# A change to a kernel

A Trainium2 kernel in raw Bass. Each change is traced through the code before it is run; then its result is given, and at the end why.

## The inputs

From the reference program:

~~~python
kernel_name = 'mk_macaron_d1_jaxref_r4_24a286'
~~~

The reference program's inputs, by name, type and shape:

~~~text
L0_attn_x: float32 [2, 2048, 256]
L0_attn_Wq: float32 [256, 256]
L0_attn_bq: float32 [256]
L0_attn_Wk: float32 [256, 256]
L0_attn_bk: float32 [256]
L0_attn_Wv: float32 [256, 256]
L0_attn_bv: float32 [256]
L0_attn_Wo: float32 [256, 256]
L0_attn_bo: float32 [256]
L0_ffn_gate_w: float32 [16, 256]
L0_ffn_Wg: float32 [16, 512, 256]
L0_ffn_Wu: float32 [16, 512, 256]
L0_ffn_Wd: float32 [16, 256, 512]
L0_ffn_Ws_g: float32 [512, 256]
L0_ffn_Ws_u: float32 [512, 256]
L0_ffn_Ws_d: float32 [256, 512]
~~~

## The kernel

This version passes the check below. Parts that the changes do not touch are left out, as marked.

~~~python
import itertools
from contextlib import ExitStack
import numpy as np
B, S, D = 2, 2048, 256
N = B * S
P = 128
NT = N // P
TPB = S // P
NQ = NT // 4
E, F = 16, 512
CAP = S * 2 // E
H, HD = 16, 16
VW = HD + 1
DC = D // P
FC = F // P
ROW = D + E
WQ = 16
EPS = 1e-5
# ... lines 19 to 25 stand in the diff
COLUMNS_AT = (32 * 1024, 64 * 1024)
TURNED_EARLY = 3
# ... lines 28 to 33 left out
ROWS_RING = 4
# ... lines 35 to 38 left out
class Signal:
    def __init__(self, sem, by):
        self.sem, self.by, self.base, self.total = sem, by, 0, 0
    def part(self, ins, amount):
        ins.then_inc(self.sem, amount)
# ... lines 44 to 52 stand in the diff
        if n > 0:
            eng.wait_ge(*self.at(n))
class Steps:
    def __init__(self, sem, names):
        self.sem, self.names, self.K = sem, names, len(names)
        self.at = {n: k for k, n in enumerate(names)}
# ... lines 59 to 63 left out
    def wait(self, eng, name, i, d=0):
        v = self.value(name, i, d)
        if isinstance(v, int) and v <= 0:
            return
        eng.wait_ge(self.sem, v)
    def done(self, ins, name):
        assert self.names[self.next] == name, (self.names[self.next], name)
        self.next = (self.next + 1) % self.K
        ins.then_inc(self.sem, 1)
    def skip(self, eng, i, names):
        first = self.at[names[0]]
        v = i * self.K + first
        if v > 0:
            eng.wait_ge(self.sem, v)
# ... lines 78 to 80 left out
        eng.sem_inc(self.sem, len(names))
def passes(eng, n, body, tail=1):
# ... lines 83 to 92 left out
        self.mode, self.S, self.V, self.P, self.free = None, 0, 0, 0, 0
        self.exps, self.scored, self.valued, self.masked = [], [], [], []
        self.ended, self.begin = {}, None
        self.before, self.step = None, None
# ... lines 97 to 101 left out
        o.mode, o.S, o.V, o.P, o.free = self.mode, self.S, self.V, self.P, self.free
        o.exps, o.scored, o.valued, o.masked = list(self.exps), list(self.scored), list(self.valued), list(self.masked)
        o.ended = dict(self.ended)
        o.before, o.step = self, step
# ... lines 106 to 114 left out
        self.NU, self.NI = len(frees), len(source)
# ... lines 116 to 129 left out
        u, at = o.S, o.pe
# ... lines 131 to 147 left out
        at = max(o.pe, o.exps[self.source[i]] + self.FREED)
# ... lines 149 to 175 left out
        n.pe, n.mode, n.P, n.free = max(o.pe + self.DRAIN, o.bank[j % 2]) + self.PIECE, "P", k + 1, w
# ... lines 177 to 182 left out
        for _ in range(self.ring):
# ... lines 184 to 228 left out
class Program:
# ... lines 230 to 242 left out
        self.shift = dram("shift", [B * H, 2, S])
    def counter(self, name, by=1):
        if name not in self.signals:
            self.signals[name] = Signal(self.own.sem(name), by)
        return self.signals[name]
    def region(self, st, name, size):
        at = self.nc.sbuf_base + -self.nc.sbuf_base % 32
# ... lines 250 to 255 left out
    def scope(self):
        st = ExitStack()
        nc = self.nc
        tag = f"{nc.next_id()}_"
        st.sb = lambda name, shape, dt=self.f32: st.enter_context(nc.sbuf_tensor(tag + name, shape, dt))
        st.ps = lambda name, shape, dt=self.f32: st.enter_context(nc.psum_tensor(tag + name, shape, dt))
        st.sem = lambda name: st.enter_context(nc.semaphore(tag + name))
        st.steps = lambda name, names: Steps(st.sem(name), names)
        return st
    def head_rows(self, a, b):
        return self.qk[a].rearrange("(b n h) s -> b n h s", b=B, h=H)[b]
    def load_stack(self, eng, dst, a, b, head, sem):
        tab, ds = self.head_rows(a, b), self.bass.ds
        for lo, n in ((0, 2 * HD), (2 * HD, HD)) if a == 0 else ((0, HD), (HD, 2 * HD)):
            eng.dma_start(dst[lo:lo + n, :].bitcast(self.f32), tab[0:n, ds(head - b * H, 1), :]).then_inc(sem, 16)
    def product3(self, pe, out, w_hi, w_lo, x_hi, x_lo, start, stop):
        pe.matmul(out, w_hi, x_hi, start=start, stop=False)
        pe.matmul(out, w_hi, x_lo, start=False, stop=False)
        return pe.matmul(out, w_lo, x_hi, start=False, stop=stop)
    def load_constants(self, st):
        nc, ALU, ACT = self.nc, self.ALU, self.ACT
        warm = st.sb("warm", [1, 1])
        self.ident = st.sb("ident", [P, P])
        self.tri = st.sb("tri", [P, P], self.bf16)
        self.ones = st.sb("ones", [P, P], self.bf16)
# ... lines 281 to 291 left out
        self.bits = st.sb("bits", [P, NBITS], self.i32)
        self.powers = st.sb("powers", [P, NBITS])
# ... lines 294 to 300 stand in the diff
        self.first_x = nc.alloc_sbuf_tensor_at("first_x", [P, EARLY, 4, D], self.f32, offset=self.stage_at + XQ_AT)
        self.columns = [nc.alloc_sbuf_tensor_at(f"columns_ahead{h}", [P, NQ, DC, 4 * P], self.f32r, offset=self.stage_at + COLUMNS_AT[h])
                        for h in range(2)]
        self.xn_ahead = nc.alloc_sbuf_tensor_at("xn_ahead", [P, AHEAD, 4, D], self.f32, offset=self.stage_at)
        self.lead_w = [nc.alloc_sbuf_tensor_at(f"lead_w{h}", [P, DC, 3 * D], self.f32r, offset=self.stage_at + LEAD_AT + h * DC * 3 * D * 4)
# ... lines 306 to 311 stand in the diff
        self.raw_masks = nc.alloc_sbuf_tensor_at("raw_masks", [P, 2 * P], self.f32, offset=self.stage_at + RAW_AT)
        self.raw_gate = nc.alloc_sbuf_tensor_at("raw_gate", [P, DC, E], self.f32, offset=self.stage_at + RAW_AT + 2 * P * 4)
        self.same_raw = same_expert
        self.s_ident, self.s_masks, self.s_gate = self.own.sem("ident_in"), self.own.sem("masks_in"), self.own.sem("gate_in")
        self.s_const = self.own.sem("constants")
        s_eps = self.own.sem("eps")
        with nc.Block() as blk:
            @blk.sync
            def _(sp):
# ... lines 321 to 323 left out
                sp.dma_start(self.ident[:, :], self.ins["c_ident"]).then_inc(self.s_ident, 16)
# ... lines 325 to 328 left out
            def _(a):
# ... lines 330 to 332 left out
            def _(dve):
                dve.memset(self.eps[:, :], EPS).then_inc(s_eps, 1)
# ... lines 335 to 340 left out
    def make_constants(self, g):
        ALU, at = self.ALU, 3 * 2 * E
# ... lines 343 to 345 left out
        g.tensor_tensor(self.gate[:, :, at + E:at + 2 * E], self.raw_gate[:, :, :], self.gate[:, :, at:at + E].bitcast(self.f32),
                        ALU.subtract).then_inc(self.s_const, 1)
# ... lines 348 to 356 left out
    def ffn(self, x, out, first=0, ready=0, lead=False):
        nc, ALU, ACT, AX, bass = self.nc, self.ALU, self.ACT, self.AX, self.bass
        f32, f32r, bf16 = self.f32, self.f32r, self.bf16
        J, NI, W = NQ, NQ + E, 4 * P
# ... lines 361 to 363 left out
        KN = 6
        with self.scope() as t:
# ... lines 366 to 393 left out
            rows = routing_at("rows", [P, 4, P], f32)
# ... lines 395 to 397 left out
            st6, mv = t.sb("st6", [P, 2, 4, 6]), t.sb("mv", [P, 2, 4, 2])
            std, rstd, shift = (t.sb(n_, [P, 2, 4]) for n_ in ("std", "rstd", "shift"))
            mx = t.sb("mx", [P, NT])
            cand, either, drop = (t.sb(n_, [P, 1], self.i32) for n_ in ("cand", "either", "drop"))
            warm = t.sb("warm", [1, 1])
            ge, cnt = t.sb("ge", [P, 4 * P], bf16), t.sb("cnt", [P, 1], self.f16)
            pGU = t.ps("pGU", [P, 4, W])
            pD = t.ps("pD", [P, 2, 2, D])
            pX, pC = t.ps("pX", [P, W]), t.ps("pC", [P, W])
            spare = xr[:, :, :, :].rearrange("p k q w -> p k (q w)")
            mean = pC[:, 0:2 * 4 * 2].rearrange("p (k j w) -> p k j w", k=2, j=4) if lead else mv
            lg, dif, ex = (spare[:, k, o:o + NT * E].rearrange("p (t e) -> p t e", e=E)
                           for k, o in ((0, 0), (0, NT * E), (1, 0)))
            lgT = spare[:, 1, NT * E:NT * E + W]
            pL = lambda b: pD[:, b, :, :].rearrange("p r d -> p (r d)")
            by_tile = lambda b: (pX, pC)[b][:, :].rearrange("p (t h e) -> p t e h", h=2, e=E)
            pT = lambda q, c: pGU[:, 2 * ((q + 1 if ready else q) % 2) + c, :]
            pG, pU = (lambda b: pGU[:, b, :]), (lambda b: pGU[:, 2 + b, :])
# ... lines 416 to 418 left out
            kept = [sum(ring(q) == k for q in range(ready, J)) for k in range(KN)]
            def xq(q):
                return held(q) if ready else (self.first_x if q < first else xq_all)[:, q, :, :]
            def xn(q):
# ... lines 423 to 453 left out
            s_x = [sig(f"x{q}", 16) for q in range(J)]
# ... lines 455 to 462 left out
            s_LT, s_L, s_turned, s_T, s_G, s_U, s_D, s_tot, s_rpe = (sig("pe_" + n_) for n_ in
                ("LT", "L", "rows", "T", "G", "U", "D", "tot", "route"))
            s_std, s_xn, s_xh, s_ex, s_gelu, s_hh, s_wh = (sig("act_" + n_) for n_ in
                ("std", "xn", "xh", "ex", "gelu", "hh", "wh"))
            s_st6, s_mv, s_rstd, s_shift, s_xl, s_soft, s_rowed, s_mul, s_hl, s_ev, s_wl, s_wt, s_dif, s_cnt, s_v, s_go, s_hot, s_idx = (
# ... lines 468 to 698 left out
            def on_tensor(t_):
# ... lines 700 to 743 left out
                def gu(s, f, hook={}, h=None):
# ... lines 745 to 755 left out
                    for w, (ps, user, by) in enumerate(((pG, s_gelu, s_G), (pU, s_mul, s_U))):
                        user.wait(t_, n - 1)
                        for (k, cut), c in itertools.product(cuts, range(DC)):
                            cols = slice(f * P, (f + 1) * P)
# ... lines 760 to 770 left out
                def down(s, h, hook={}):
                    d = s - 2
                    if h == 0:
# ... lines 774 to 777 left out
                        else:
                            s_wl.wait(t_, 3 * newest(d) + 3)
# ... lines 780 to 782 left out
                    for q in (2 * h, 2 * h + 1):
                        for c in range(FC):
                            if lead and s == NI and q == 0:
                                t_.wait_ge(*s_hl.at(4 * d + c + 1))
                            m = rows_down(d, q, c, pD[:, q // 2, q % 2, :])
                            if (q, c) == (2 * h + 1, FC - 1):
# ... lines 789 to 806 stand in the diff
                    if c == FC - 1:
                        s_Dq.done(m)
                def last_item(s):
# ... lines 810 to 816 left out
                    t_.wait_ge(*s_hl.at(4 * d + FC))
                    s_wl.wait(t_, 3 * newest(d) + 3)
# ... lines 819 to 823 left out
                    t_.wait_ge(*s_hl.at(4 * d + 2 * FC - 1))
                    last_row(d, 2, range(FC - 1))
                    t_.wait_ge(*s_hl.at(4 * d + 2 * FC))
                    last_row(d, 2, range(FC - 1, FC))
                    last_row(d, 3, range(FC))
                def turn(item, c):
                    if c == 0:
                        s_rows[item % 2].wait(t_, (item - J) // 2 + 1)
                    if item > J:
                        s_xl.wait(t_, lowered(item - 1) + c + 1)
# ... lines 834 to 883 left out
                        gu(s, 2)
                        gu(s, 3)
# ... lines 886 to 894 stand in the diff
                    a.wait_ge(*s_mv.at(n + 1))
                    s_rstd.wait(a, n - 1)
                    s_std.done(a.activation(std[:, n % 2, :], mean[:, n % 2, :, 1], ACT.Sqrt, bias=self.eps[:, :]))
                def normalize(q):
                    n = q - ready
                    a.wait_ge(*s_shift.at(n + 1))
                    if ready:
                        s_LT.wait(a, ring(q) + 1 if ring(q) < AHEAD else 0)
                    elif q >= KN:
                        s_stored[q % KN].wait(a, 1)
                        s_LT.wait(a, q - KN + 1)
                    for j in range(4):
                        m = a.activation(xn(q)[:, j, :], xq(q)[:, j, :], ACT.Identity, bias=shift[:, n % 2, j:j + 1],
                                         scale=rstd[:, n % 2, j:j + 1])
                    s_xn.done(m)
                def columns(q):
                    a.wait_ge(*s_LT.at(q + 1))
                    for c in range(DC):
                        s_xh.done(a.activation(XT[0][:, q, c, :], pT(q, c), ACT.Copy))
# ... lines 914 to 936 left out
                def exps(b):
                    a.wait_ge(*s_dif.at(b + 1))
                    tiles = slice(b * TPB, (b + 1) * TPB)
                    s_ex.done(a.activation(ex[:, tiles, :], dif[:, tiles, :], ACT.Exp))
                def hidden(s, f, h=None):
                    gelu(s, f, h)
                    high(s, f, h)
                def gelu(s, f, h=None):
                    n, cut = number(s, f, h), piece_of(h)
                    a.wait_ge(*s_G.at(n + 1))
                    s_mul.wait(a, n - 1)
                    s_gelu.done(a.activation(gl[:, f % 2, cut], pG(f % 2)[:, cut], ACT.Gelu))
                def high(s, f, h=None):
                    i = s - 1
                    n, cut = number(s, f, h), piece_of(h)
                    a.wait_ge(*s_mul.at(n + 1))
                    if f == 0:
                        s_D.wait(a, 2 * (i - 1))
                    s_hh.done(a.activation(hT[0][:, i % 2, f, cut], hf[:, f % 2, cut], ACT.Copy))
# ... lines 956 to 997 left out
                for s in range(1, NI + 1):
# ... lines 999 to 1026 left out
                    if lead and s == NI:
                        s_D.wait(a, 2 * (NI - 1))
                        s_wl.wait(a, 3 * E)
                        self.counter("proj_w", 16).wait(a, 2)
                        s_wh.done(a.activation(self.lead_w[0][:, :, :], self.qkv_raw[:, :, :], ACT.Copy))
                    hidden(s, 1)
# ... lines 1033 to 1048 stand in the diff
                    if ready:
                        v.wait_ge(*self.added)
                    else:
                        v.wait_ge(*s_x[q].at(1))
                    s_mv.wait(v, n - 1)
                    for j in range(4):
                        m = v.bn_stats(st6[:, n % 2, j, :], xq(q)[:, j, :])
                    s_st6.done(m)
                    v.wait_ge(*s_st6.at(n + 1))
                    s_std.wait(v, n - 1)
                    s_shift.wait(v, n - 1)
                    self.settle(v)
                    for j in range(4):
                        m = v.bn_aggr(mean[:, n % 2, j, :], st6[:, n % 2, j, :])
                    s_mv.done(m)
                def scale(q):
                    n = q - ready
                    v.wait_ge(*s_std.at(n + 1))
                    s_xn.wait(v, n - 1)
                    s_rstd.done(v.reciprocal(rstd[:, n % 2, :], std[:, n % 2, :]))
                    v.wait_ge(*s_rstd.at(n + 1))
                    if lead:
                        s_shift.done(v.scalar_tensor_tensor(shift[:, n % 2, :], mean[:, n % 2, :, 0], -1.0, rstd[:, n % 2, :],
                                                            ALU.mult, ALU.mult))
                    else:
                        for j in range(4):
                            m = v.tensor_scalar(shift[:, n % 2, j:j + 1], mean[:, n % 2, j, 0:1], rstd[:, n % 2, j:j + 1], -1.0,
                                                ALU.mult, ALU.mult)
                        s_shift.done(m)
                def low_columns(q):
                    for c in range(DC):
                        v.wait_ge(*s_xh.at(2 * q + c + 1))
                        s_xl.done(v.tensor_tensor(XT[1][:, q, c, :], pT(q, c), XT[0][:, q, c, :].bitcast(f32), ALU.subtract))
# ... lines 1082 to 1088 left out
                def softmax_out(b):
# ... lines 1090 to 1094 left out
                    total = mx[:, ts].rearrange("p (t j) -> p j t", j=4).unsqueeze(3).to_broadcast([P, 4, 4, E])
# ... lines 1096 to 1159 left out
                def evacuate_last(d, rows=range(4)):
                    k = d % 2
                    s_sc[k].wait(v, (d - J) // 2)
                    s_wt.wait(v, d - J + 1)
                    for q in rows:
                        v.wait_ge(*s_Dq.at(q + 1))
                        s_evq.done(v.tensor_scalar(eo[:, k, q, :], own_bank(q), wt[:, k, q:q + 1], 0.5,
                                                   ALU.mult, ALU.mult))
# ... lines 1168 to 1191 left out
                def split(item, w):
                    s_wh.wait(v, 3 * (item - J) + w + 1)
                    split_lo(v, slot(item), w, s_wl)
# ... lines 1195 to 1225 stand in the diff
                    s_wl.done(v.tensor_tensor(self.lead_w[1][:, :, :], self.qkv_raw[:, :, :], self.lead_w[0][:, :, :].bitcast(f32),
# ... lines 1227 to 1232 stand in the diff
                    low_columns(TURNED_EARLY)
                    scale(J - 1)
# ... lines 1235 to 1255 left out
                for s in range(1, J + 1):
                    side(s, "b")
                    mul(s, 0)
                    if s == 1:
                        v.wait_ge(*s_turned.at(1))
                        s_rowed.done(v.tensor_copy(rows[:, :, :], pX[:, :].rearrange("p (j k) -> p j k", k=P)))
                        v.wait_ge(*s_rowed.at(1))
# ... lines 1263 to 1328 left out
            def on_gpsimd(g):
# ... lines 1330 to 1395 left out
                for d in range(J):
                    g.wait_ge(*s_ev.at(2 * (d + 1)))
                    s_so[d % 2].done(g.dma_start(ov[d], eo[:, d % 2, :, :]))
                    if d == J - 3:
                        g.wait_ge(*s_idx.at(1))
                        g.wait_ge(*s_scores.at(1))
                        for k in range(KN):
                            s_stored[k].wait(g, kept[k])
# ... lines 1404 to 1411 left out
    def projections(self, st, x):
        nc, ALU, ACT, bass, AX = self.nc, self.ALU, self.ACT, self.bass, self.AX
        f32, f32r, bf16, sig = self.f32, self.f32r, self.bf16, self.counter
        J, W, KS = NQ, 4 * P, ROWS_RING
        with self.scope() as t:
# ... lines 1417 to 1422 left out
            bias, minus_bias = t.sb("bias", [P, 4]), t.sb("minus_bias", [P, 4])
            head_of = t.sb("head_of", [P, 32], bf16)
            xq_ring = t.sb("xq", [P, 2, 4, D])
            xq = lambda q: xq_ring[:, q % 3 - 1, :, :] if q > 1 and q % 3 else self.lead_x[q % 3][:, :, :]
# ... lines 1427 to 1433 stand in the diff
            squares = t.sb("squares", [P, 6, W], bf16)
            norm, top = t.sb("norm", [P, J // 2]), t.sb("top", [P, 1])
            best, prod = t.sb("best", [1, 2]), t.sb("prod", [1, 1])
            zero, warm = self.sq_at("zero", [B * H, 512], f32), t.sb("warm", [1, 1])
            pX = t.ps("pX", [P, DC, W])
            pQ = t.ps("pQ", [P, 3, W])
# ... lines 1440 to 1446 stand in the diff
            s_late = [sig(f"proj_scattered{e}", 32) for e in range(2)]
            def scattered(eng):
                for k in range(2):
                    eng.wait_ge(*s_sent[k].at(0))
                    eng.wait_ge(*s_late[k].at(1))
            s_T, s_Q, s_V, s_N, s_tt = (sig("proj_pe_" + n_) for n_ in ("T", "Q", "V", "N", "top"))
            s_std, s_xn, s_xh, s_sq, s_hi, s_ve = (sig("proj_act_" + n_) for n_ in ("std", "xn", "xh", "sq", "hi", "v"))
            s_set, s_st6, s_mv, s_rstd, s_shift, s_xl, s_turn, s_norm, s_top, s_flag = (
# ... lines 1455 to 1465 left out
            def on_sync(sp):
                def load(q):
                    if q == 3:
                        s_T.wait(sp, 2)
                    else:
                        s_xn.wait(sp, q - 2)
# ... lines 1472 to 1474 left out
                def store(n):
# ... lines 1476 to 1482 left out
                    from_ = both[:, n % KS, :, :, :].rearrange("p h u w -> p (h u) w").bitcast(f32)
# ... lines 1484 to 1487 left out
                for q in range(J):
# ... lines 1489 to 1494 left out
                    for half_ in range(2):
# ... lines 1496 to 1502 left out
                        for hh, at in enumerate(REST_AFTER):
                            if at == (q, half_):
                                self.load_head(sp, 0, hh, slice(S // 2, S), self.s_rest)
# ... lines 1506 to 1515 stand in the diff
                    t_.wait_ge(*s_xl.at(2 * (q + 1)))
                    s_sq.wait(t_, n - 2)
                    s_turn.wait(t_, n - 2)
                    for c in range(DC):
# ... lines 1520 to 1535 stand in the diff
                        s_ve.wait(t_, 2 * (q - 1) + r + 1)
                        for j in range(2):
# ... lines 1538 to 1542 left out
                def norms(q):
                    t_.wait_ge(*s_sq.at(4 * (q + 1)))
                    s_norm.wait(t_, q // 2)
                    for a_ in range(2):
                        at = 64 * a_ + 32 * (q % 2)
# ... lines 1548 to 1564 stand in the diff
                        rows(2)
                    if q + 1 < J:
# ... lines 1567 to 1576 left out
                s_tt.done(t_.transpose(pN[0:1, 0:P], top[:, :], self.ident[:, :]))
                for _ in range(FILL):
# ... lines 1579 to 1589 stand in the diff
                                         scale=rstd[:, q % 2, j:j + 1])
                    s_xn.done(m)
                def columns(q):
                    s_V.wait(a, 2 * (q - 1))
                    for c in range(DC):
                        a.wait_ge(*s_T.at(2 * q + c + 1))
                        s_xh.done(a.activation(xT[0][:, q % 2, c, :], pX[:, c, :], ACT.Copy))
                def square(n):
                    a.wait_ge(*(s_Q if n == 4 * J - 1 else s_turn).at(n + 1))
# ... lines 1599 to 1601 left out
                def high(n):
                    a.wait_ge(*(s_y.at(n + 1) if n < 2 * J - 1 else s_last_y.at(1)))
                    self.s_rows[n % KS].wait(a, n // KS)
                    s_hi.done(a.activation(half[0][:, n % KS, :, :], turns[n % 3][:, 0:2, :], ACT.Copy))
                def value(q, halves=range(2)):
                    for r in halves:
                        a.wait_ge(*s_V.at(2 * q + r + 1))
                        dst = self.vres[:, 4 * q + 2 * r:4 * q + 2 * r + 2, 0:H * VW].rearrange("p t (h w) -> p t h w", w=VW)
                        a.wait_ge(*s_clear.at(2))
# ... lines 1611 to 1620 stand in the diff
                    if q >= 1:
                        high(2 * q - 1)
# ... lines 1623 to 1637 left out
                a.activation(warm[:, :], self.eps[0:1, :], ACT.Exp)
                value(J - 1, (1,))
# ... lines 1640 to 1665 stand in the diff
                    s_shift.done(m)
                def low_columns(q):
                    for c in range(DC):
                        v.wait_ge(*s_xh.at(2 * q + c + 1))
                        s_xl.done(v.tensor_tensor(xT[1][:, q % 2, c, :], pX[:, c, :], xT[0][:, q % 2, c, :].bitcast(f32), ALU.subtract))
                def rotate(n):
                    q, u, k = n // 4, n % 2, n // 2 % 3
                    v.wait_ge(*(s_sq.at(n) if n == 4 * J - 1 else s_Q.at(n + 1)))
# ... lines 1674 to 1691 left out
                    s_norm.done(v.tensor_reduce(norm[:, q // 2:q // 2 + 1], pN[:, :], AX.X, ALU.max))
                s_set.done(v.memset(head_of[:, :], 0.0))
# ... lines 1694 to 1702 stand in the diff
                for q in range(J):
                    rotate(4 * q)
# ... lines 1705 to 1737 left out
            def on_gpsimd(g):
# ... lines 1739 to 1756 left out
                def low(n):
                    g.wait_ge(*s_hi.at(n + 1))
                    s_lo.done(g.tensor_tensor(half[1][:, n % KS, :, :], turns[n % 3][:, 0:2, :],
                                              half[0][:, n % KS, :, :].bitcast(f32), ALU.subtract))
                for n in range(2 * J - 1):
                    turned(n)
                    if n == 0:
                        g.wait_ge(*s_xn.at(2))
                        s_clear.done(g.memset(self.sk[:, 0, :, :].bitcast(f32), 1.0))
                    if 1 <= n <= POOL_LOW:
                        low(n - 1)
        return {"sync": on_sync, "tensor": on_tensor, "scalar": on_scalar, "vector": on_vector, "gpsimd": on_gpsimd}
    def load_projection_weights(self, sp):
# ... lines 1770 to 1772 left out
    def exact_shift(self):
        nc, ALU, ACT, bass, AX = self.nc, self.ALU, self.ACT, self.bass, self.AX
        KR, NEG = 3 * HD, -1e30
        OFF = S - P
        with self.scope() as t:
# ... lines 1778 to 1780 left out
            ident = t.sb("ident", [P, P], self.bf16)
# ... lines 1782 to 1789 left out
            s_ld, s_st, s_go = self.own.sem("load"), self.own.sem("store"), self.own.sem("go")
            s_mask, s_ident, s_again = self.own.sem("mask"), self.own.sem("ident"), self.own.sem("again")
            def guarded(eng, body):
                eng.wait_ge(*self.s_flag.at(3))
# ... lines 1794 to 1889 left out
        at = 64 * (hh % 2) + 3 * HD
# ... lines 1891 to 1893 left out
    def attention(self, x, out):
        nc, ALU, ACT, bass = self.nc, self.ALU, self.ACT, self.bass
        f32, f32r, sig = self.f32, self.f32r, self.counter
        NG, GH = B * H // 4, 4
        QB = S // 512
        KR = 3 * HD + 2
        GB = NG // B
        NR = 4
        RING = 3
        UNFED, BETWEEN = 3, 10
        with self.scope() as t:
# ... lines 1905 to 1912 left out
            st6, mv = t.sb("st6", [P, 4, 6]), t.sb("mv", [P, 4, 2])
# ... lines 1914 to 1916 left out
            bias, bias_v = t.sb("bias", [P, D]), t.sb("bias_v", [P, DC])
# ... lines 1918 to 2007 left out
            warm, minus = t.sb("warm", [1, 1]), t.sb("minus", [P, P], self.f32r)
# ... lines 2009 to 2227 left out
            def on_vector(v):
# ... lines 2229 to 2278 left out
                def statistics(m):
                    v.wait_ge(*s_free.at(place[m, 1, 1] + 1))
                    for j in range(4):
                        i = v.bn_stats(st6[:, j, :], mine_of(m)[:, j, :])
                    link(i)
                    self.settle(v)
                    for j in range(4):
                        i = v.bn_aggr(mv[:, j, :], st6[:, j, :])
                    link(i)
# ... lines 2288 to 2297 left out
                def normalize(m):
                    if m != APART:
                        s_out[m % 4].wait(v, m // 4 + 1)
                    for j in range(4):
                        i = v.tensor_scalar(rows_of(m, j), mine_of(m)[:, j, :], root[:, j:j + 1], shift[:, j:j + 1], ALU.mult, ALU.add)
                    self.s_norm.done(i)
# ... lines 2304 to 2338 left out
                def low_columns(q):
                    for c in range(DC):
                        v.wait_ge(*s_xh.at(2 * q + c + 1))
                        s_xl.done(v.tensor_tensor(self.columns[1][:, q, c, :], pT(q, c), self.columns[0][:, q, c, :].bitcast(f32), ALU.subtract))
# ... lines 2343 to 2345 left out
    def attn(self, x, out):
        sig = self.counter
        with self.scope() as st:
# ... lines 2349 to 2355 left out
            assert nc_at(self.nc) == self.stage_at + XQ_AT + 32 * 1024
            self.unsafe = st.sb("unsafe", [1, 1], self.i32)
            self.s_rows = [sig(f"rows_stored{k}", 16) for k in range(ROWS_RING)]
            self.s_rest = sig("rest", 16 * 16)
            self.s_ld = [[sig(f"loaded{k}{pair}", 16 * 10) for pair in range(2)] for k in range(2)]
            project, shift, attend = self.projections(st, x), self.exact_shift(), self.attention(x, out)
            return [project, shift, attend]
    def block(self, *stages):
        with self.nc.Block() as blk:
            @blk.sync
            def _(sp):
# ... lines 2367 to 2370 left out
            def _(t_):
# ... lines 2372 to 2375 left out
            def _(a):
# ... lines 2377 to 2380 left out
            def _(v):
# ... lines 2382 to 2385 left out
            def _(g):
# ... lines 2387 to 2389 left out
def build(nc, ins, out):
    prog = Program(nc, ins, out)
    with prog.scope() as st:
        prog.own, prog.signals = st, {}
        prog.load_constants(st)
        prog.block(prog.ffn(ins["x"], prog.x1, first=EARLY, lead=True))
        for made in prog.signals.values():
            made.base = made.total
        attention = prog.attn(prog.x1, prog.x2)
        prog.block(*attention, prog.ffn(prog.x2, out, ready=READY))
# ... lines 2400 to 2431 left out
def kernel(**inputs):
# ... lines 2433 to 2437 left out
    ins = {n: nc.dram_tensor(n, a.shape, mybir.dt.from_np(a.dtype), kind="ExternalInput").ap()
# ... lines 2439 to 2443 left out
~~~

## The check

Each version is built for the chip and then run in the instruction-level simulator with its race detector on. The run must end, and the outputs must be finite and agree with the reference within bounds. A version can fail by a data race, a semaphore race, a deadlock, NaN or inf, wrong values, a read of memory that it has not written, or a refusal by the build. The simulator fills memory that was never written with NaN and refuses most reads of bytes that still belong to an earlier tile. The race detector takes semaphore waits and drains, with what follows from them, as order. Queue order serves between TensorE's matmuls and transposes, except in the row-tile case below; on another engine it does not order a compute instruction's write after an earlier compute instruction's read, whatever the distance. It also counts as data races, when nothing orders them, two engines on one PSUM bank and 32-partition quadrant, reads included; two matmuls from different row tiles of one tiling mode into one bank and quadrant; and two Pool instructions in which different Q7 cores both read or both write the same 16 partitions, the cores being counted from each operand's start partition. A wait on an engine's compute instruction covers its earlier compute instructions. Most reads of SBUF or PSUM bytes last written under another tensor's name are refused, padding included.

## Change 1, to the kernel above

~~~diff
--- before.py
+++ after.py
@@ -19,7 +19,6 @@
 SAFE_NORMS = 14000.0
 XQ_AT = 100 * 1024
 EARLY = 2
-WARM = 40
 EO_AT, TRIG_AT = 164 * 1024, 132 * 1024 + 32
 LEAD_AT = 16 * 1024
 QKV_AT = 216 * 1024
@@ -44,9 +43,9 @@
         self.total += amount
     def done(self, ins):
         self.part(ins, self.by)
-    def bump(self, eng):
-        eng.sem_inc(self.sem, self.by)
-        self.total += self.by
+    def bump(self, eng, n=1):
+        eng.sem_inc(self.sem, n * self.by)
+        self.total += n * self.by
     def at(self, n):
         return self.sem, self.base + int(n * self.by)
     def wait(self, eng, n):
@@ -294,7 +293,6 @@
         self.gate = st.sb("gate", [P, DC, 7 * 2 * E], self.f32r)
         self.eps = st.sb("eps", [P, 1])
         self.token_of = st.sb("token_of", [P, TPB, E], self.f16)
-        self.lead = st.sb("lead", [P, 2, 4])
         self.last_rows = st.sb("last_rows", [P, 2, CAP // P], self.i32)
         self.settled = st.sem("settled")
         self.stage_at = nc.sbuf_base + -nc.sbuf_base % 32
@@ -306,6 +304,8 @@
                        for h in range(2)]
         self.lead_x = [nc.alloc_sbuf_tensor_at(f"lead_x{q}", [P, 4, D], self.f32, offset=self.stage_at + LEAD_AT + 2 * DC * 3 * D * 4 + q * 4 * D * 4)
                        for q in range(2)]
+        self.turned_x = [nc.alloc_sbuf_tensor_at(f"turned_x{h}", [P, 2, DC, 4 * P], self.f32r, offset=self.stage_at + (48 + 8 * h) * 1024)
+                         for h in range(2)]
         self.eo = nc.alloc_sbuf_tensor_at("eo", [P, 2, 4, D], self.f32, offset=self.stage_at + EO_AT)
         self.trig = nc.alloc_sbuf_tensor_at("trig", [P, 2, S], self.f32, offset=self.stage_at + TRIG_AT)
         self.qkv_raw = nc.alloc_sbuf_tensor_at("qkv_raw", [P, DC, 3 * D], self.f32, offset=QKV_AT)
@@ -789,18 +789,39 @@
                                 s_D.done(m)
                             if (q, c) in hook:
                                 side(s, hook[q, c])
+                def turn_lead():
+                    t_.wait_ge(*s_xn.at(J + 1))
+                    t_.wait_ge(*s_rowed.at(2))
+                    t_.wait_ge(*s_gelu.at(4 * NI))
+                    for c in range(DC):
+                        for j in range(4):
+                            m = t_.transpose(pGU[:, c, j * P:(j + 1) * P], self.lead_x[0][:, j, c * P:(c + 1) * P], self.ident[:, :])
+                        s_T.done(m)
+                def rows_lead():
+                    t_.wait_ge(*s_mul.at(4 * NI))
+                    s_wl.wait(t_, 3 * E + 1)
+                    t_.wait_ge(*s_xl.at(DC * (NI + 1)))
+                    for n in range(2):
+                        for c in range(DC):
+                            cols = slice(n * P, (n + 1) * P)
+                            m = self.product3(t_, pGU[:, 2 + n, :], self.lead_w[0][:, c, cols], self.lead_w[1][:, c, cols],
+                                              self.turned_x[0][:, 0, c, :], self.turned_x[1][:, 0, c, :], c == 0, c == DC - 1)
+                        s_turned.done(m)
+                    t_.wait_ge(*s_turned.at(3))
                 def last_down(d):
                     t_.wait_ge(*s_hl.at(4 * d + FC - 1))
                     s_wl.wait(t_, 3 * newest(d) + 3)
                     s_ev.wait(t_, 2 * d)
-                    for q in range(2):
+                    for q in range(3):
                         for c in range(FC - 1):
                             rows_down(d, q, c, own_bank(q))
                     t_.wait_ge(*s_hl.at(4 * (d + 1)))
                     for q in range(4):
-                        for c in range(FC - 1 if q < 2 else 0, FC):
+                        for c in range(FC - 1 if q < 3 else 0, FC):
                             m = rows_down(d, q, c, own_bank(q))
                         s_Dq.done(m)
+                        if q == 2:
+                            turn_lead()
                 def last_row(d, q, chunks):
                     for c in chunks:
                         m = rows_down(d, q, c, own_bank(q))
@@ -886,9 +907,7 @@
                 if not lead:
                     last_item(NI)
                 if lead:
-                    for _ in range(WARM):
-                        t_.matmul(pG(0)[:, 0:P], self.ones[:, :], self.ones[:, :],
-                                  start=True, stop=True)
+                    rows_lead()
             def on_scalar(a):
                 def deviation(q):
                     n = q - ready
@@ -1033,16 +1052,26 @@
                     if J - 3 <= s < J:
                         split(J, s - J + 3)
                     hidden(s, 2)
-                    hidden(s, 3)
+                    gelu(s, 3)
+                    if lead and s == NI:
+                        a.activation(warm[:, :], self.eps[0:1, :], ACT.Sqrt)
+                    high(s, 3)
+                def lead_rows(q, tiles):
+                    for j in tiles:
+                        m = a.activation(self.lead_x[q][:, j, :], self.lead_x[q][:, j, :], ACT.Identity, bias=shift[:, q, j:j + 1],
+                                         scale=rstd[:, q, j:j + 1])
+                    return m
                 if lead:
-                    s_mv.wait(a, J + 1)
-                    s_std.done(a.activation(std[:, J % 2, :], mv[:, J % 2, :, 1], ACT.Sqrt, bias=self.eps[:, :]))
-                    s_shift.wait(a, J + 1)
-                    for j in range(4):
-                        m = a.activation(self.lead_x[0][:, j, :], self.lead_x[0][:, j, :], ACT.Identity, bias=self.lead[:, 1, j:j + 1],
-                                         scale=self.lead[:, 0, j:j + 1])
-                    s_xn.done(m)
-                    s_xn.wait(a, J + 1)
+                    a.wait_ge(*s_mv.at(J + 2))
+                    s_std.done(a.activation(std[:, :, :], mv[:, :, :, 1], ACT.Sqrt, bias=self.eps[:, :]))
+                    a.wait_ge(*s_shift.at(J + 1))
+                    s_xn.done(lead_rows(0, (2, 3)))
+                    lead_rows(1, (0,))
+                    for c in range(DC):
+                        a.wait_ge(*s_T.at(2 * DC + c + 1))
+                        s_xh.done(a.activation(self.turned_x[0][:, 0, c, :], pGU[:, c, :], ACT.Copy))
+                    s_xn.done(lead_rows(1, (1, 2, 3)))
+                    a.wait_ge(*s_xn.at(J + 2))
             def on_vector(v):
                 def statistics(q):
                     n = q - ready
@@ -1195,31 +1224,43 @@
                 def split_at(s, at):
                     for item, w in splits(s, at):
                         split(item, w)
-                def lead_statistics():
-                    self.counter("proj_x_lead0", 16).wait(v, 1)
-                    s_mv.wait(v, J)
+                def lead_statistics(q):
+                    self.counter(f"proj_x_lead{q}", 16).wait(v, 1)
                     for j in range(4):
-                        m = v.bn_stats(st6[:, J % 2, j, :], self.lead_x[0][:, j, :])
+                        m = v.bn_stats(st6[:, q, j, :], self.lead_x[q][:, j, :])
                     s_st6.done(m)
-                    s_st6.wait(v, J + 1)
-                    s_std.wait(v, J)
+                    v.wait_ge(*s_st6.at(J + q + 1))
                     self.settle(v)
                     for j in range(4):
-                        m = v.bn_aggr(mv[:, J % 2, j, :], st6[:, J % 2, j, :])
+                        m = v.bn_aggr(mv[:, q, j, :], st6[:, q, j, :])
                     s_mv.done(m)
-                    s_std.wait(v, J + 1)
-                    s_rstd.done(v.reciprocal(self.lead[:, 0, :], std[:, J % 2, :]))
-                    s_rstd.wait(v, J + 1)
-                    s_shift.done(v.scalar_tensor_tensor(self.lead[:, 1, :], mv[:, J % 2, :, 0], -1.0, self.lead[:, 0, :],
-                                                        ALU.mult, ALU.mult))
+                def lead_scale():
+                    v.wait_ge(*s_mv.at(J + 2))
+                    v.wait_ge(*s_std.at(J + 1))
+                    s_rstd.done(v.reciprocal(rstd[:, :, :], std[:, :, :]))
+                    v.wait_ge(*s_rstd.at(J + 1))
+                    s_shift.done(v.scalar_tensor_tensor(shift[:, :, :], mv[:, :, :, 0], -1.0, rstd[:, :, :], ALU.mult, ALU.mult))
+                    v.wait_ge(*s_shift.at(J + 1))
+                    for j in range(2):
+                        m = v.tensor_scalar(self.lead_x[0][:, j, :], self.lead_x[0][:, j, :], rstd[:, 0, j:j + 1], shift[:, 0, j:j + 1],
+                                            ALU.mult, ALU.add)
+                    s_rowed.done(m)
+                def lead_low_columns():
+                    for c in range(DC):
+                        v.wait_ge(*s_xh.at(DC * NI + c + 1))
+                        s_xl.done(v.tensor_tensor(self.turned_x[1][:, 0, c, :], pGU[:, c, :], self.turned_x[0][:, 0, c, :].bitcast(f32),
+                                                    ALU.subtract))
                 def last_steps(s):
                     if s == NI + 1:
-                        lead_statistics()
-                        evacuate_last(NI - 1)
+                        lead_scale()
+                        evacuate_last(NI - 1, range(3))
+                        lead_low_columns()
+                        evacuate_last(NI - 1, (3,))
                         return
                     mul(s, 0)
                     low(s, 0)
                     evacuate(s, 0)
+                    lead_statistics(0)
                     evacuate(s, 1)
                     self.counter("proj_w", 16).wait(v, 2)
                     s_wh.wait(v, 3 * E + 1)
@@ -1227,6 +1268,8 @@
                                               ALU.subtract))
                     for f in range(1, FC):
                         mul(s, f)
+                        if f == 1:
+                            lead_statistics(1)
                         low(s, f)
                 if ready:
                     statistics(J - 1)
@@ -1427,7 +1470,7 @@
             xn = t.sb("xn", [P, 2, 4, D])
             st6, mv = t.sb("st6", [P, 2, 4, 6]), t.sb("mv", [P, 2, 4, 2])
             std, rstd, shift = (t.sb(n_, [P, 2, 4]) for n_ in ("std", "rstd", "shift"))
-            xT = [self.sk_at(f"xT{h}", [P, 2, DC, W], f32r, (16 + 8 * h) * 1024) for h in range(2)]
+            xT = [self.turned_x[h][:, :, :, :] for h in range(2)]
             turns = [turn_pair[:, 0, :, :], turn_pair[:, 1, :, :], turn_last[:, :, :]]
             both = self.rows_at("halves", [P, KS, 2, 2, W], f32r)
             half = [both[:, :, h, :, :] for h in range(2)]
@@ -1440,7 +1483,6 @@
             pV = t.ps("pV", [P, 2, 2, D])
             pN = t.ps("pN", [P, W])
             s_x = [sig(f"x{k}", 16) for k in range(3)]
-            s_x1 = sig("proj_x_lead1", 16)
             s_c, s_zero = sig("proj_const", 16), sig("proj_zero", 16)
             s_trig_first, s_trig = sig("proj_trig_first", 16), sig("proj_trig", 16)
             s_sent = [sig(f"scattered{k}", 64) for k in range(2)]
@@ -1506,10 +1548,11 @@
             def on_tensor(t_):
                 def turn(q):
                     t_.wait_ge(*s_xn.at(q + 1))
+                    from_ = self.lead_x[1][:, :, :] if q == 1 else xn[:, q % 2, :, :]
                     for c in range(DC):
                         s_xl.wait(t_, 2 * (q - 1) + c + 1)
                         for j in range(4):
-                            m = t_.transpose(pX[:, c, j * P:(j + 1) * P], xn[:, q % 2, j, c * P:(c + 1) * P], self.ident[:, :])
+                            m = t_.transpose(pX[:, c, j * P:(j + 1) * P], from_[:, j, c * P:(c + 1) * P], self.ident[:, :])
                         s_T.done(m)
                 def rows(n):
                     q, k = n // 4, n % 4
@@ -1520,16 +1563,6 @@
                         cols = slice(k * P, (k + 1) * P)
                         m = self.product3(t_, pQ[:, n % 3, :], w[0][:, c, cols], w[1][:, c, cols],
                                           xT[0][:, q % 2, c, :], xT[1][:, q % 2, c, :], c == 0, c == DC - 1)
-                    s_Q.done(m)
-                def first_rows():
-                    cols = slice(0, P)
-                    for c in range(DC):
-                        t_.wait_ge(*s_xh.at(c + 1))
-                        for h in range(2):
-                            t_.matmul(pQ[:, 0, :], w[h][:, c, cols], xT[0][:, 0, c, :], start=(c, h) == (0, 0), stop=False)
-                    for c in range(DC):
-                        t_.wait_ge(*s_xl.at(c + 1))
-                        m = t_.matmul(pQ[:, 0, :], w[0][:, c, cols], xT[1][:, 0, c, :], start=False, stop=c == DC - 1)
                     s_Q.done(m)
                 def values(q, halves=range(2)):
                     for r in halves:
@@ -1548,17 +1581,13 @@
                         for u in range(2):
                             m = t_.matmul(pN[at:at + 32, :], head_of[:, :], squares[:, (4 * q + 2 * a_ + u) % 6, :], start=u == 0, stop=u == 1)
                     s_N.done(m)
-                for c in range(DC):
-                    for j in range(4):
-                        m = t_.transpose(pX[:, c, j * P:(j + 1) * P], self.lead_x[0][:, j, c * P:(c + 1) * P], self.ident[:, :])
-                    s_T.done(m)
+                s_T.bump(t_, DC)
+                s_Q.bump(t_, 2)
                 t_.wait_ge(*s_set.at(2))
                 for q in range(J):
-                    if q == 0:
-                        first_rows()
-                    else:
+                    if q >= 1:
                         rows(4 * q)
-                    rows(4 * q + 1)
+                        rows(4 * q + 1)
                     if q >= 1:
                         norms(q - 1)
                     else:
@@ -1579,11 +1608,11 @@
                     t_.matmul(pX[:, 0, 0:P], self.ones[:, :], self.ones[:, :], start=True, stop=True)
             def on_scalar(a):
                 def deviation(q):
-                    a.wait_ge(*s_mv.at(q))
-                    s_rstd.wait(a, q - 2)
+                    a.wait_ge(*s_mv.at(q - 1))
+                    s_rstd.wait(a, q - 3)
                     s_std.done(a.activation(std[:, q % 2, :], mv[:, q % 2, :, 1], ACT.Sqrt, bias=self.eps[:, :]))
                 def normalize(q):
-                    s_shift.wait(a, q)
+                    s_shift.wait(a, q - 1)
                     s_T.wait(a, 2 * (q - 1))
                     for j in range(4):
                         m = a.activation(xn[:, q % 2, j, :], xq(q)[:, j, :], ACT.Identity, bias=shift[:, q % 2, j:j + 1],
@@ -1611,10 +1640,8 @@
                         for j in range(2):
                             m = a.activation(dst[:, j, :, 0:HD], pV[:, r, j, :].rearrange("p (h w) -> p h w", w=HD), ACT.Copy)
                         s_ve.done(m)
-                s_xn.bump(a)
-                columns(0)
-                deviation(1)
-                normalize(1)
+                s_xn.bump(a, 2)
+                s_xh.bump(a, DC)
                 for q in range(J):
                     square(4 * q)
                     square(4 * q + 1)
@@ -1640,26 +1667,23 @@
                 high(2 * J - 1)
             def on_vector(v):
                 def statistics(q):
-                    if q == 1:
-                        v.wait_ge(*s_x1.at(0))
-                    else:
-                        s_x[q % 3].wait(v, q // 3 + (q % 3 == 2))
-                    s_mv.wait(v, q - 2)
+                    s_x[q % 3].wait(v, q // 3 + (q % 3 == 2))
+                    s_mv.wait(v, q - 3)
                     for j in range(4):
                         m = v.bn_stats(st6[:, q % 2, j, :], xq(q)[:, j, :])
                     s_st6.done(m)
-                    v.wait_ge(*s_st6.at(q))
-                    s_std.wait(v, q - 2)
-                    s_shift.wait(v, q - 2)
+                    v.wait_ge(*s_st6.at(q - 1))
+                    s_std.wait(v, q - 3)
+                    s_shift.wait(v, q - 3)
                     self.settle(v)
                     for j in range(4):
                         m = v.bn_aggr(mv[:, q % 2, j, :], st6[:, q % 2, j, :])
                     s_mv.done(m)
                 def scale(q):
-                    v.wait_ge(*s_std.at(q))
+                    v.wait_ge(*s_std.at(q - 1))
                     s_xn.wait(v, q - 1)
                     s_rstd.done(v.reciprocal(rstd[:, q % 2, :], std[:, q % 2, :]))
-                    v.wait_ge(*s_rstd.at(q))
+                    v.wait_ge(*s_rstd.at(q - 1))
                     for j in range(4):
                         m = v.tensor_scalar(shift[:, q % 2, j:j + 1], mv[:, q % 2, j, 0:1], rstd[:, q % 2, j:j + 1], -1.0,
                                             ALU.mult, ALU.mult)
@@ -1694,9 +1718,7 @@
                 v.wait_ge(*s_set.at(1))
                 with nc.allow_low_precision(reason="zeros and ones"):
                     s_set.done(v.tensor_reduce(head_of[:, 0:H], self.ident[:, :].rearrange("p (w h) -> p h w", h=H), AX.X, ALU.add))
-                statistics(1)
-                low_columns(0)
-                scale(1)
+                s_xl.bump(v, DC)
                 v.wait_ge(*s_c.at(1))
                 s_set.done(v.tensor_scalar(minus_bias[:, :], bias[:, :], -1.0, None, ALU.mult))
                 v.wait_ge(*s_set.at(3))
~~~

### Trace

1. The hunks in order.
- `WARM` goes.
- `Signal.bump` takes a count.
- `self.lead` goes.
- `turned_x[h]`, f32r [128, 2, 2, 512], 8 KiB each, is placed at stage 48 and 56 KiB.
- TensorE: new `turn_lead` and `rows_lead`; `last_down` pre-runs three rows instead of two; the warm matmuls go.
- ScalarE: `high(s, 3)` is split from `gelu`, with a Sqrt warm-up between; a new lead tail touches std, `lead_x`, `pGU`, `turned_x[0]`, `s_xn`, `s_T`, `s_xh`.
- VectorE: `lead_statistics(q)`, `lead_scale`, `lead_low_columns`.
- Projections: xT becomes `turned_x`; the first two row products and the q = 1 normalization go; bumps on `s_T`, `s_Q`, `s_xn`, `s_xh`, `s_xl`; statistics indices shift by one.

2. Constants: J = NQ = 8, E = 16, NI = 24, DC = 2, FC = 4. `bump(t_, DC)` adds DC to the semaphore and to `total`, so later `at` values stay consistent. Closed by `self.total += n * self.by`.

3. Does the lead start too early on statistics? `lead_statistics(0)` waits on `proj_x_lead0`, writes `st6[:, 0]`, and its `s_st6` value is J+1 = 9; q = 1 gives 10. The removed `s_mv.wait(v, J)` guarded the write of `st6` after an earlier `bn_aggr` read. `scale(J - 1)` waited for `s_std.at(8)`, which ScalarE gives only after `s_mv.at(8)`, so the order still stands. In lead mode the earlier means lie in `pC`, so `mv` has no earlier lead reader.

4. `lead_scale` and ScalarE: ScalarE waits `s_mv.at(J + 2)` = 10 and writes all of std, giving `s_std` 9. VectorE waits 9, writes rstd (9), waits, writes shift (9), waits, then rewrites tiles 0 and 1 of `lead_x[0]` and raises `s_rowed` to 2, the first having come at s == 1. ScalarE waits `s_shift.at(9)` and rewrites tiles 2 and 3, raising `s_xn` to 9. Disjoint tiles, both awaited in `turn_lead` by `s_xn.at(J + 1)` and `s_rowed.at(2)`. No cycle: VectorE then needs `s_Dq` 1 to 3, all raised before `turn_lead`.

5. `turn_lead` writes `pGU[:, 0]` and `pGU[:, 1]`. Their last readers are the gelus; `s_gelu.at(4 * NI)` = 96 covers 24 items of 4. Each c then does `s_T.done(m)`. The write side is guarded.

6. The reader is `a.wait_ge(*s_T.at(2 * DC + c + 1))`, so ScalarE waits for 5 and then 6. What is the count of `s_T` before `turn_lead`? The done lines of `turn(item, c)` are left out, so the count must come from printed uses. `turn` likely runs per expert item (`item - J`) and per c, which would give 16 × 2 = 32 transposed halves.

7. Cross-check against the other semaphores in this change. `lead_low_columns` waits `s_xh.at(DC * NI + c + 1)` = 49 and 50, so `s_xh` stood at 48 before: `columns(q)` gives 2 × 8 = 16, and the expert items give the other 32. Each of the copies behind these counts needs a TensorE signal. `columns` uses `s_LT` once per q. `s_turned` is fixed at 1 before the lead by `s_turned.at(3)` after two further dones. `s_L`, `s_tot` and `s_rpe` belong by name to logits and routing; `s_G`, `s_U` and `s_D` to products. The one left for the items is `s_T`, which then stands at 32, and the awaited values should be 33 and 34. Waits for 5 and 6 were met about three expert items in.

8. Is ScalarE held by anything else? Its order is `s_xn.done(lead_rows(0, (2, 3)))`, `lead_rows(1, (0,))`, then the Copy from `pGU[:, c, :]`. TensorE begins its transposes only after that same `s_xn` value, so ScalarE has nothing that orders its read after the transposes. `s_shift.at(J + 1)` is earlier than `turn_lead` too. Therefore ScalarE reads `pGU` banks 0 and 1 unordered with TensorE writes to the same banks and quadrants. The Trainium skill's PSUM page states that two engines on one bank and quadrant at once collide with no arbitration. This is a data race and, on a late transpose, also stale gelu inputs in `turned_x[0]`.

9. `lead_low_columns` waits on `s_xh`, so VectorE inherits the missing order: its `pGU[:, c, :]` read also follows only ScalarE's premature copy. `rows_lead` waits `s_xl.at(50)`, which is then met by those reads.

10. `last_down` with three early rows: `own_bank(2)` is in lines left out, so whether its bank is free before the last `s_hl` cannot be settled here.

11. `rows_lead`: banks 2 and 3 were read by the multiply, closed by `s_mul.at(96)`; `lead_w[1]` is closed by `s_wl.wait(t_, 3 * E + 1)`. Three products over two c make one accumulation group per bank, start only at c == 0. Legal.

12. Projections: `s_Q.bump(t_, 2)` means that `pQ[:, 0]` and `pQ[:, 1]` must already hold the products. The scope's `pX` takes two banks, so `pQ` starts at bank 2, and these are `pGU` banks 2 and 3 if both scopes start at bank 0. `rotate(0)` then reads under `pQ` what was written under `pGU`. The check refuses most reads of bytes last written under another tensor's name, so this is a second suspicion, met in the next block and after step 8. `turned_x` itself keeps its name across the two blocks, so xT is clean there.

13. Does a load overwrite `lead_x[1]` before `turn(1)` reads it, now that `s_xn` is bumped by 2? `xq(4)` has 4 % 3 = 1 and goes to `xq_ring[:, 0]`; only q = 1 uses `lead_x[1]`. `load(3)` targets `lead_x[0]`, whose reads ended in the previous stage. Closed by the `q > 1 and q % 3` test.

14. Statistics indices: q = 2 is the first, with `s_st6.at(1)`; q = 4 reuses slot 0 and waits `s_mv` 1, `s_std` 1, `s_shift` 1. Consistent with the removed q = 1 round.

15. Ranking. Met first is ScalarE's copy from `pGU` after the already satisfied `s_T.at(5)`: it is unordered on every schedule, provided that `s_T` counts the expert transposes as step 7 derives. The cross-name `pQ` read comes later. The forecast is a data race in PSUM at the end of the first feed-forward stage.

Verdict before the run: it fails with a data race (chance of passing: 12 in 100).

### Result

The version read memory that it had not written, or went out of bounds.

~~~text
RuntimeError: Attempt to read data for psum tensor 6679_pQ (id: 6) accessed memory that's potentially conflicting with
  - 95_pGU (line 260, 
~~~

## Trying a fix

Step 12 found it: `6679_pQ` is the projections' tensor and `95_pGU` the feed-forward's, both banks 2 and 3; the message is cut after "line 260,". Writer and reader need one name. Also, Pool's `s_xn.at(2)`, now bumped, no longer protects `lead_x[1]`, likely under `self.sk[:, 0]`, from its memset.

~~~diff
--- before.py
+++ after.py
@@ -402,4 +402,8 @@
             warm = t.sb("warm", [1, 1])
             ge, cnt = t.sb("ge", [P, 4 * P], bf16), t.sb("cnt", [P, 1], self.f16)
+            if lead:
+                with self.scope() as early:
+                    early.ps("pQ_below", [P, DC, W])
+                    self.lead_q = early.ps("pQ", [P, 3, W])
             pGU = t.ps("pGU", [P, 4, W])
             pD = t.ps("pD", [P, 2, 2, D])
@@ -805,5 +809,5 @@
                         for c in range(DC):
                             cols = slice(n * P, (n + 1) * P)
-                            m = self.product3(t_, pGU[:, 2 + n, :], self.lead_w[0][:, c, cols], self.lead_w[1][:, c, cols],
+                            m = self.product3(t_, self.lead_q[:, n, :], self.lead_w[0][:, c, cols], self.lead_w[1][:, c, cols],
                                               self.turned_x[0][:, 0, c, :], self.turned_x[1][:, 0, c, :], c == 0, c == DC - 1)
                         s_turned.done(m)
@@ -1480,5 +1484,6 @@
             zero, warm = self.sq_at("zero", [B * H, 512], f32), t.sb("warm", [1, 1])
             pX = t.ps("pX", [P, DC, W])
-            pQ = t.ps("pQ", [P, 3, W])
+            t.ps("pQ_banks", [P, 3, W])
+            pQ = self.lead_q
             pV = t.ps("pV", [P, 2, 2, D])
             pN = t.ps("pN", [P, W])
@@ -1784,5 +1789,5 @@
                     turned(n)
                     if n == 0:
-                        g.wait_ge(*s_xn.at(2))
+                        g.wait_ge(*s_T.at(4))
                         s_clear.done(g.memset(self.sk[:, 0, :, :].bitcast(f32), 1.0))
                     if 1 <= n <= POOL_LOW:
~~~

`rows_lead` and `rotate` now use one handle on banks 2 to 4, after two reserved banks; scopes already return closures whose handles outlive them, and both PSUM totals stay at eight. `s_T.at(4)` follows the transposes of `lead_x[1]`. Risks are allocator behaviour with the early scope, a wait cycle through left-out projection lines, and the unsettled `own_bank(2)`. Passing is more likely than not. Chance of passing: 68 in 100.

The patched version passed the check.

The run confirms the shared handle; it was not run on a chip. Writer and reader are tied in code, on the same banks. "Both banks 2 and 3" is inexact: `pQ` spans 2 to 4, `pGU` 0 to 3. That the memset reaches `lead_x[1]` was a guess at left-out lines; `s_T.at(4)`, tested by no run alone, gives up overlap with `turn(1)`. `pQ_banks` must still match the early scope.

## Why change 1 failed

The deciding rule is the check's: most reads of bytes last written under another tensor's name are refused, and VectorE's read of `pQ` here is one of them. Before the change, `first_rows` and `rows(1)` wrote `pQ` in the projection stage itself, ahead of `rotate`.

For the reported read only the checker objects: the PSUM page of the Trainium skill says data persists in the banks and that nothing resets it, so the sums would still be there. For that read the patch changes only the name under which the same products reach the same banks, so it quiets the check and cures no fault that a chip would meet. No chip run is shown.

The trace in hindsight. Step 12 reached the real cause, but ranked it second. Steps 6 to 9 put a race on `a.wait_ge(*s_T.at(2 * DC + c + 1))` first. Step 7 gave `s_T` a count of 32 by eliminating other semaphores by name, and assumed one TensorE signal per copy. `columns` shows otherwise: a single `s_LT.at(q + 1)` releases DC copies. The change itself sets `2 * DC` beside `DC * NI`, which says that the two counts differ. The patched version leaves those waits as they were and passes the race detector, so the claimed race does not stand, and step 9 falls with it. Step 15's "on every schedule" rested on that guess, whereas the name conflict was certain.

Step 13 asked only about loads over `lead_x[1]`, and its answer for them holds. It did not visit the memset of `self.sk`, another possible writer of those bytes.

To carry over. When a change hands results in PSUM or SBUF from one stage to the next, check that writer and reader use one tensor and not merely the same bytes, since this check refuses most such reads otherwise; rank such a certain refusal above a race whose semaphore count was only inferred.
